# Attention block: K projection moved to the score banks, attention output moved to the head banks, and the per-tile order on PE, ScalarE and VectorE rearranged to match

A Trainium2 kernel in raw Bass, reviewed for correctness before it was run.

## The reference

~~~python
import numpy as np
import jax
import jax.numpy as jnp
def _softmax(x, axis=-1):
    return jax.nn.softmax(x, axis=axis)
def _gelu(x):
    return jax.nn.gelu(x, approximate=True)
def _silu(x):
    return jax.nn.silu(x)
def _sigmoid(x):
    return jax.nn.sigmoid(x)
def _layernorm(x, axis=-1, eps=1e-05):
    m = jnp.mean(x, axis=axis, keepdims=True)
    v = jnp.var(x, axis=axis, keepdims=True)
    return (x - m) / jnp.sqrt(v + eps)
def _scatter_add(tgt, idx, src, axis=0):
    return tgt.at[idx].add(src)
def _segment_sum(src, seg, n):
    return jax.ops.segment_sum(src, seg, n)
kernel_name = 'mk_xattn_ffn_d1_seqx_r8_8bc891'
def setup_inputs(seed: int=0):
    np.random.seed(seed)
    _w = jnp.asarray
    def _rec_inputs():
        import jax
        import jax.numpy as jnp
        _rk = jax.random.key(seed)
        x = -0.0002928 + 1 * jax.random.normal(jax.random.fold_in(_rk, 1), (128, 64, 128), jnp.float32)
        _lenS = 64 - jax.random.randint(jax.random.fold_in(_rk, 7), (128,), 0, max(1, 64 // 4) + 1, jnp.int32)
        _lenS2 = 64 - jax.random.randint(jax.random.fold_in(_rk, 8), (128,), 0, max(1, 64 // 4) + 1, jnp.int32)
        _ctx_1024P = jax.random.normal(jax.random.fold_in(_rk, 11), (128, 16, 128), jnp.float32)
        _ctx_1024c = jax.random.dirichlet(jax.random.fold_in(_rk, 511), 0.3 * jnp.ones((16,), jnp.float32), (128, 64))
        _ctx_1024t = jnp.einsum('bsk,bkd->bsd', _ctx_1024c, _ctx_1024P)
        _ctx_1024t = _ctx_1024t * jax.lax.rsqrt(jnp.mean(jnp.square(_ctx_1024t)) + 1e-12) * 0.953939
        ctx_1024 = -1.39393e-06 + 0.999914 * (_ctx_1024t + 0.3 * jax.random.normal(jax.random.fold_in(_rk, 611), (128, 64, 128), jnp.float32))
        fside_BxSx4_0 = jax.random.uniform(jax.random.fold_in(_rk, 12), (128, 64, 4), jnp.float32, 0.0, 0.999884)
        return (x, ctx_1024, fside_BxSx4_0)
    x, ctx_1024, fside_BxSx4_0 = _rec_inputs()
    def _L0_xattn_setup():
        import jax, jax.numpy as jnp
        import numpy as np
        D_MODEL = 128
        H = 16
        D_K = 64
        D_V = 64
        D_G = D_MODEL // H
        WAVE_LEN = 1000.0
        B = 8
        N = 64
        def box_relational_embedding(boxes, dim_g=D_G):
            x_min, y_min, x_max, y_max = jnp.split(boxes, 4, axis=-1)
            cx = (x_min + x_max) * 0.5
            cy = (y_min + y_max) * 0.5
            w = x_max - x_min + 1.0
            h = y_max - y_min + 1.0
            delta_x = jnp.log(jnp.clip(jnp.abs((cx - jnp.swapaxes(cx, 1, 2)) / w), 0.001, None))
            delta_y = jnp.log(jnp.clip(jnp.abs((cy - jnp.swapaxes(cy, 1, 2)) / h), 0.001, None))
            delta_w = jnp.log(w / jnp.swapaxes(w, 1, 2))
            delta_h = jnp.log(h / jnp.swapaxes(h, 1, 2))
            pos = jnp.stack([delta_x, delta_y, delta_w, delta_h], axis=-1)
            n_freq = dim_g // 8
            feat_range = jnp.arange(n_freq, dtype=jnp.float32)
            dim_mat = 1.0 / WAVE_LEN ** (feat_range / n_freq)
            mul = (100.0 * pos)[..., None] * dim_mat
            b, n = (pos.shape[0], pos.shape[1])
            mul = mul.reshape(b, n, n, 4 * n_freq)
            return jnp.concatenate([jnp.sin(mul), jnp.cos(mul)], axis=-1)
        key = jax.random.key(seed)
        ks = jax.random.split(key, 12)
        s = 0.02
        inp = {'queries': jax.random.normal(ks[0], (B, N, D_MODEL), jnp.float32), 'keys': jax.random.normal(ks[1], (B, N, D_MODEL), jnp.float32), 'values': jax.random.normal(ks[2], (B, N, D_MODEL), jnp.float32), 'boxes': jax.random.uniform(ks[3], (B, N, 4), jnp.float32), 'Wq': jax.random.normal(ks[4], (H * D_K, D_MODEL), jnp.float32) * s, 'bq': jnp.zeros((H * D_K,), jnp.float32), 'Wk': jax.random.normal(ks[5], (H * D_K, D_MODEL), jnp.float32) * s, 'bk': jnp.zeros((H * D_K,), jnp.float32), 'Wv': jax.random.normal(ks[6], (H * D_V, D_MODEL), jnp.float32) * s, 'bv': jnp.zeros((H * D_V,), jnp.float32), 'Wo': jax.random.normal(ks[7], (D_MODEL, H * D_V), jnp.float32) * s, 'bo': jnp.zeros((D_MODEL,), jnp.float32), 'Wg': jax.random.normal(ks[8], (H, D_G), jnp.float32) * s, 'bg': jnp.zeros((H,), jnp.float32)}
        return inp
    _L0_xattn_all = _L0_xattn_setup()
    _L0_xattn_in = {k: v for k, v in _L0_xattn_all.items() if k in ('Wq', 'bq', 'Wk', 'bk', 'Wv', 'bv', 'Wo', 'bo', 'Wg', 'bg')}
    del _L0_xattn_all
    def _L0_ffn_setup():
        import jax, jax.numpy as jnp
        import numpy as np
        H = 128
        I = 4 * H
        E = 8
        K = 2
        B, S = (2, 128)
        STD = 0.02 / np.sqrt(H)
        key = jax.random.key(seed)
        ks = jax.random.split(key, 8)
        x = jax.random.normal(ks[0], (B, S, H), dtype=jnp.float32)
        gate_w = jax.random.normal(ks[1], (H, E), dtype=jnp.float32) * STD
        bias = jnp.zeros((E,), dtype=jnp.float32)
        up_w = jax.random.normal(ks[2], (E, H, I), dtype=jnp.float32) * STD
        up_b = jnp.zeros((E, I), dtype=jnp.float32)
        down_w = jax.random.normal(ks[3], (E, I, H), dtype=jnp.float32) * STD
        down_b = jnp.zeros((E, H), dtype=jnp.float32)
        sw_up = jax.random.normal(ks[4], (H, I), dtype=jnp.float32) * STD
        sb_up = jnp.zeros((I,), dtype=jnp.float32)
        sw_down = jax.random.normal(ks[5], (I, H), dtype=jnp.float32) * STD
        sb_down = jnp.zeros((H,), dtype=jnp.float32)
        return {'x': x, 'gate_w': gate_w, 'bias': bias, 'up_w': up_w, 'up_b': up_b, 'down_w': down_w, 'down_b': down_b, 'sw_up': sw_up, 'sb_up': sb_up, 'sw_down': sw_down, 'sb_down': sb_down}
    _L0_ffn_all = _L0_ffn_setup()
    _L0_ffn_in = {k: v for k, v in _L0_ffn_all.items() if k in ('gate_w', 'bias', 'up_w', 'up_b', 'down_w', 'down_b', 'sw_up', 'sb_up', 'sw_down', 'sb_down')}
    del _L0_ffn_all
    return {'x': x, 'ctx_1024': ctx_1024, 'fside_BxSx4_0': fside_BxSx4_0, 'L0_xattn_Wq': _L0_xattn_in['Wq'], 'L0_xattn_bq': _L0_xattn_in['bq'], 'L0_xattn_Wk': _L0_xattn_in['Wk'], 'L0_xattn_bk': _L0_xattn_in['bk'], 'L0_xattn_Wv': _L0_xattn_in['Wv'], 'L0_xattn_bv': _L0_xattn_in['bv'], 'L0_xattn_Wo': _L0_xattn_in['Wo'], 'L0_xattn_bo': _L0_xattn_in['bo'], 'L0_xattn_Wg': _L0_xattn_in['Wg'], 'L0_xattn_bg': _L0_xattn_in['bg'], 'L0_ffn_gate_w': _L0_ffn_in['gate_w'], 'L0_ffn_bias': _L0_ffn_in['bias'], 'L0_ffn_up_w': _L0_ffn_in['up_w'], 'L0_ffn_up_b': _L0_ffn_in['up_b'], 'L0_ffn_down_w': _L0_ffn_in['down_w'], 'L0_ffn_down_b': _L0_ffn_in['down_b'], 'L0_ffn_sw_up': _L0_ffn_in['sw_up'], 'L0_ffn_sb_up': _L0_ffn_in['sb_up'], 'L0_ffn_sw_down': _L0_ffn_in['sw_down'], 'L0_ffn_sb_down': _L0_ffn_in['sb_down']}
def reference(x, ctx_1024, fside_BxSx4_0, L0_xattn_Wq, L0_xattn_bq, L0_xattn_Wk, L0_xattn_bk, L0_xattn_Wv, L0_xattn_bv, L0_xattn_Wo, L0_xattn_bo, L0_xattn_Wg, L0_xattn_bg, L0_ffn_gate_w, L0_ffn_bias, L0_ffn_up_w, L0_ffn_up_b, L0_ffn_down_w, L0_ffn_down_b, L0_ffn_sw_up, L0_ffn_sb_up, L0_ffn_sw_down, L0_ffn_sb_down):
    import jax
    import jax.numpy as jnp
    def _L0_xattn_ref(queries, keys, values, boxes, Wq, bq, Wk, bk, Wv, bv, Wo, bo, Wg, bg):
        import jax, jax.numpy as jnp
        import numpy as np
        D_MODEL = 128
        H = 16
        D_K = 64
        D_V = 64
        D_G = D_MODEL // H
        WAVE_LEN = 1000.0
        B = 8
        N = 64
        def box_relational_embedding(boxes, dim_g=D_G):
            x_min, y_min, x_max, y_max = jnp.split(boxes, 4, axis=-1)
            cx = (x_min + x_max) * 0.5
            cy = (y_min + y_max) * 0.5
            w = x_max - x_min + 1.0
            h = y_max - y_min + 1.0
            delta_x = jnp.log(jnp.clip(jnp.abs((cx - jnp.swapaxes(cx, 1, 2)) / w), 0.001, None))
            delta_y = jnp.log(jnp.clip(jnp.abs((cy - jnp.swapaxes(cy, 1, 2)) / h), 0.001, None))
            delta_w = jnp.log(w / jnp.swapaxes(w, 1, 2))
            delta_h = jnp.log(h / jnp.swapaxes(h, 1, 2))
            pos = jnp.stack([delta_x, delta_y, delta_w, delta_h], axis=-1)
            n_freq = dim_g // 8
            feat_range = jnp.arange(n_freq, dtype=jnp.float32)
            dim_mat = 1.0 / WAVE_LEN ** (feat_range / n_freq)
            mul = (100.0 * pos)[..., None] * dim_mat
            b, n = (pos.shape[0], pos.shape[1])
            mul = mul.reshape(b, n, n, 4 * n_freq)
            return jnp.concatenate([jnp.sin(mul), jnp.cos(mul)], axis=-1)
        b, nq, _ = queries.shape
        nk = keys.shape[1]
        emb = box_relational_embedding(boxes)
        g = jax.nn.relu(jnp.einsum('bnmd,hd->bhnm', emb, Wg) + bg[None, :, None, None])
        q = (queries @ Wq.T + bq).reshape(b, nq, H, D_K).transpose(0, 2, 1, 3)
        k = (keys @ Wk.T + bk).reshape(b, nk, H, D_K).transpose(0, 2, 1, 3)
        v = (values @ Wv.T + bv).reshape(b, nk, H, D_V).transpose(0, 2, 1, 3)
        a = jnp.einsum('bhqd,bhkd->bhqk', q, k) / jnp.sqrt(jnp.float32(D_K))
        mn = jax.nn.softmax(jnp.log(jnp.clip(g, 1e-06, None)) + a, axis=-1)
        out = jnp.einsum('bhqk,bhkd->bqhd', mn, v).reshape(b, nq, H * D_V)
        return out @ Wo.T + bo
    def _L0_ffn_ref(x, gate_w, bias, up_w, up_b, down_w, down_b, sw_up, sb_up, sw_down, sb_down):
        import jax, jax.numpy as jnp
        import numpy as np
        H = 128
        I = 4 * H
        E = 8
        K = 2
        B, S = (2, 128)
        STD = 0.02 / np.sqrt(H)
        b, s, h = x.shape
        xf = x.reshape(-1, h)
        T = xf.shape[0]
        scores = jax.nn.sigmoid(xf @ gate_w + bias)
        top_scores, top_idx = jax.lax.top_k(scores, K)
        top_scores = top_scores / (jnp.sum(top_scores, axis=-1, keepdims=True) + 1e-06)
        w = jnp.zeros((T, E), dtype=xf.dtype).at[jnp.arange(T)[:, None], top_idx].add(top_scores)
        up = jnp.einsum('th,ehi->tei', xf, up_w) + up_b
        hact = jax.nn.gelu(up, approximate=False)
        eo = jnp.einsum('tei,eih->teh', hact, down_w) + down_b
        combined = jnp.einsum('teh,te->th', eo * 0.1, w)
        shared = (jax.nn.gelu(xf @ sw_up + sb_up, approximate=False) @ sw_down + sb_down) * 0.1
        out = (shared + combined).reshape(b, s, h)
        out = out / (jnp.max(jnp.abs(out), axis=-1, keepdims=True) + 1e-06)
        return out
    x = x + _L0_xattn_ref(_layernorm(x, axis=-1), ctx_1024, ctx_1024, fside_BxSx4_0, L0_xattn_Wq, L0_xattn_bq, L0_xattn_Wk, L0_xattn_bk, L0_xattn_Wv, L0_xattn_bv, L0_xattn_Wo, L0_xattn_bo, L0_xattn_Wg, L0_xattn_bg)
    x = x + _L0_ffn_ref(_layernorm(x, axis=-1), L0_ffn_gate_w, L0_ffn_bias, L0_ffn_up_w, L0_ffn_up_b, L0_ffn_down_w, L0_ffn_down_b, L0_ffn_sw_up, L0_ffn_sb_up, L0_ffn_sw_down, L0_ffn_sb_down)
    return x
_drawn_inputs = setup_inputs
def setup_inputs(seed=0):
    import zlib
    import numpy as np
    out = dict(_drawn_inputs(seed))
    spreads = {'L0_xattn_bq': (0.0, 0.8),
     'L0_xattn_bk': (0.0, 0.8),
     'L0_xattn_bv': (0.0, 0.1),
     'L0_xattn_bo': (0.0, 0.1),
     'L0_xattn_bg': (0.0, 0.1),
     'L0_ffn_bias': (0.0, 0.1),
     'L0_ffn_up_b': (0.0, 0.8),
     'L0_ffn_down_b': (0.0, 0.1),
     'L0_ffn_sb_up': (0.0, 0.8),
     'L0_ffn_sb_down': (0.0, 0.1)}
    factors = {'L0_xattn_Wq': 8.0,
     'L0_xattn_Wk': 8.0,
     'L0_ffn_up_w': 8.0,
     'L0_ffn_down_w': 8.0,
     'L0_ffn_sw_up': 8.0,
     'L0_ffn_sw_down': 7.167}
    for name, (base, spread) in spreads.items():
        noise = np.random.default_rng([zlib.crc32(name.encode()), seed]).standard_normal(out[name].shape)
        drawn = base * np.exp(spread * noise) if base else spread * noise
        out[name] = jnp.asarray(drawn.astype(out[name].dtype))
    for name, factor in factors.items():
        out[name] = (out[name] * factor).astype(out[name].dtype)
    return out
~~~

## The kernel before

This version passed the check below.

Parts that the change does not touch are left out, as marked.

~~~python
from contextlib import ExitStack
from math import pi
import concourse.bass as bass
from concourse import mybir
F32 = mybir.dt.float32
BF16 = mybir.dt.bfloat16
I32 = mybir.dt.int32
U32 = mybir.dt.uint32
ALU = mybir.AluOpType
ACT = mybir.ActivationFunctionType
X = mybir.AxisListType.X
P = 128
S = 64
H = 16
DK = 64
HP = H // 2
NB = 4
Q = 4
U = 2
NF = 8
E = 8
FB = 4
LN_EPS = 1e-5
ROW = P + 1
NOWHERE = 1 << 30
BANK = 512
ROUND = 1.5 * 2.0 ** 23
NO_SIGN = 0x7FFFFFFF
TURNS = 100.0 / (2 * pi)
SIN_SCALE = 6.283185
# ... lines 31 to 53 left out
def setup_block(nc, ctx, w, d):
    ld = ctx.enter_context(nc.semaphore("weights_loaded"))
    brd = ctx.enter_context(nc.semaphore("bias_rows_loaded"))
    hi = ctx.enter_context(nc.semaphore("high_parts"))
    lo = ctx.enter_context(nc.semaphore("low_parts"))
    cst = ctx.enter_context(nc.semaphore("constants_set"))
    spread = ctx.enter_context(nc.semaphore("value_bias_spread"))
    prod = ctx.enter_context(nc.semaphore("value_bias_projected"))
    step = ctx.enter_context(nc.semaphore("bias_split_steps"))
    with ExitStack() as c:
        raw = c.enter_context(nc.sbuf_tensor("raw_weights", [P, 4, H * DK], F32))
        nb = 2 * H * DK + 16 * H
        braw = c.enter_context(nc.sbuf_tensor("raw_bias_rows", [P, nb], F32))
        bpart = c.enter_context(nc.sbuf_tensor("bias_part", [P, nb], BF16))
        bvs = c.enter_context(nc.sbuf_tensor("value_bias_spread_sb", [P, HP, P], F32))
        bvc = c.enter_context(nc.sbuf_tensor("value_bias_cols", [P, HP], F32))
        bob = c.enter_context(nc.sbuf_tensor("out_bias_rows", [P, P], F32))
        yb = c.enter_context(nc.psum_tensor("bias_psum", [P, P], F32))
# ... lines 72 to 83 left out
        def _(act):
            act.wait_ge(ld, 16 * 8)
            for n in range(4):
                act.activation(w["split"][:, n, 0, :], raw[:, n, :], ACT.Copy).then_inc(hi, 1)
        @block.gpsimd
        def _(pool):
            for name in ("qbd", "pbd"):
                pool.memset(w[name][:, :, :], 0.0).then_inc(cst, 1)
            pool.memset(w["ones"][:, :], 1.0).then_inc(cst, 1)
            pool.memset(w["minus_half"][:, :], -0.5).then_inc(cst, 1)
            pool.memset(w["quarter"][:, :], pi / 2).then_inc(cst, 1)
            pool.wait_ge(cst, 5)
        @block.vector
        def _(dve):
            dve.memset(w["brows"][:, :], 0.0).then_inc(step, 1)
            dve.wait_ge(brd, 16)
            for n, row in enumerate((0, 32, 64)):
                dve.wait_ge(step, 1 + 3 * n)
                dve.tensor_copy(bpart[:, :], braw[:, :]).then_inc(step, 1)
                dve.wait_ge(step, 2 + 3 * n)
                dve.tensor_copy(w["brows"][row:row + 1, :], bpart[row:row + 1, :]).then_inc(step, 1)
                dve.tensor_tensor(braw[:, :], braw[:, :], bpart[:, :], ALU.subtract).then_inc(step, 1)
            dve.wait_ge(ld, 16 * 8)
# ... lines 107 to 116 left out
        def _(pe):
            pe.wait_ge(spread, HP)
            for j in range(HP):
                mm = pe.matmul(yb[:, :], bvs[:, j, :], raw[:, 3, j * P:(j + 1) * P],
                               start=(j == 0), stop=(j == HP - 1))
            mm.then_inc(prod, 1)
def relations_block(nc, ctx, w, d, ft, mtab, T):
    G = min(16, T // 2)
    NG = T // G
    def sem(n):
        return ctx.enter_context(nc.semaphore(n))
# ... lines 128 to 134 left out
    with ExitStack() as c:
        def sb(n, s):
            return c.enter_context(nc.sbuf_tensor(n, s, F32))
# ... lines 138 to 145 left out
        ps = c.enter_context(nc.psum_tensor("turn_psum", [P, 2, BANK], F32))
        block = c.enter_context(nc.Block())
        def flat(x):
            return x.rearrange("p g c m -> p (g c m)")
        def tile_pairs(eng, g, body):
# ... lines 151 to 181 left out
        def _(dve):
# ... lines 183 to 193 left out
            def copy_out(k, u, n, first):
# ... lines 195 to 197 left out
                if not first:
                    dve.wait_ge(st_s[0], n * 16)
                dve.tensor_copy(fto[:, 0, :], ps[:, 0, :]).then_inc(out_s[0], 1)
            for g in range(NG):
                u = g % 2
# ... lines 203 to 211 left out
                dve.wait_ge(log_s, g + 1)
                L, W, Fr, A = flat(dist[:, u]), flat(whole[:, :, :, :]), flat(frac[:, :, :, :]), flat(afrac[:, :, :, :])
                dve.tensor_scalar(W, L, TURNS, ROUND, ALU.mult, ALU.add).then_inc(rnd_s, 1)
                dve.wait_ge(rnd_s, 2 * g + 1)
# ... lines 216 to 238 left out
        def _(act):
            def copy_out(k, u, n, first):
# ... lines 241 to 243 left out
                if not first:
                    act.wait_ge(st_s[1], n * 16)
                act.activation(fto[:, 1, :], ps[:, 1, :], ACT.Copy).then_inc(out_s[1], 1)
            for g in range(NG):
                act.wait_ge(clip_s, g + 1)
                act.wait_ge(siz_s, g + 1)
                act.activation(flat(dist[:, g % 2]), flat(dist[:, g % 2]), ACT.Ln).then_inc(log_s, 1)
                fv = feat[:, :, :, :].rearrange("p g m f -> p g f m")
                if g >= 1:
# ... lines 253 to 260 left out
        def _(pe):
            def turn(g, k, wait_out):
# ... lines 263 to 266 left out
                for q in range(NB):
                    mm = pe.transpose(ps[:, u, q * P:(q + 1) * P], row[:, q * P:(q + 1) * P], w["ident"][:, :])
                mm.then_inc(turn_s, 1)
            pe.wait_ge(cos_s, 1)
            for k in range(G):
                turn(0, k, k >= 2)
            with pe.Fori(1, NG) as g:
                pe.wait_ge(cos_s, g + 1)
                for k in range(G):
                    turn(g, k, True)
def attention_block(nc, ctx, w, d, ft, x2d, T):
    sem = lambda n: ctx.enter_context(nc.semaphore(n))
# ... lines 279 to 283 left out
    xT_s, xh_s, xl_s = sem("x_turned"), sem("xT_high"), sem("xT_low")
    q_s, k_s, v_s = sem("q_done"), sem("k_done"), sem("v_done")
    qa, ka, kd, va = sem("q_out"), sem("k_out_act"), sem("k_out_dve"), sem("v_out")
    sc_s, g_s, mx_s, sub_s, exp_s, p_s = sem("scores_done"), sem("gates_done"), sem("row_max"), sem("shifted"), sem("exps"), sem("probs")
    pT_s, pa, pd = sem("probs_turned"), sem("probs_out_act"), sem("probs_out_dve")
    gated, summed, inverted = sem("exps_gated"), sem("exps_summed"), sem("sums_inverted")
    o_s, oh_s, ol_s, y_s, x2_s = (sem(n) for n in ("heads_done", "headsT_high", "headsT_low", "attn_out", "x2_ready"))
    with ExitStack() as c:
        sb = lambda n, s, dt=F32: c.enter_context(nc.sbuf_tensor(n, s, dt))
        xt, xn, xb = sb("x_tile", [P, 2, P]), sb("x_norm", [P, 2, P]), sb("x_plus_bias", [P, 2, P])
        ct, cT = sb("ctxT_tile", [P, 2, P]), sb("ctxT_parts", [P, 2, 2, P], BF16)
        xT = sb("xT_parts", [P, 2, P], BF16)
        fts = sb("feature_tile", [P, 2, BANK])
        st6, mv, var, rs = sb("bn", [P, 2, 6]), sb("mean_var", [P, 2, 2]), sb("var_eps", [P, 2, 1]), sb("rstd", [P, 2, 1])
        kT = sb("kT", [P, H, S])
        z, mx = sb("logits", [P, H, S]), sb("row_maximum", [P, H])
        total, inv = sb("exp_sums", [P, H]), sb("inverse_sums", [P, H])
        oT = sb("headsT_parts", [P, 2, HP, P], BF16)
        x2 = sb("x2_tile", [P, 2, P])
        ps = c.enter_context(nc.psum_tensor("attn_psum", [P, 8, BANK], F32))
        flat = ps[:, :, :].rearrange("p b n -> p (b n)")
        SC = flat[:, 0:2 * BANK].rearrange("p (h k) -> p h k", k=S)
        GA = flat[:, 2 * BANK:4 * BANK]
        XQ = flat[:, 4 * BANK:6 * BANK].rearrange("p (j n) -> p j n", n=P)
        YT = flat[:, 6 * BANK:8 * BANK].rearrange("p (j n) -> p j n", n=P)
        AO = ps[:, 3, 0:P]
        qbd, pbd, v, split = w["qbd"], w["pbd"], w["v"], w["split"]
        block = c.enter_context(nc.Block())
        @block.sync
        def _(sp):
            def loads(t, u, wait_free):
                if wait_free:
                    sp.wait_ge(xb_s, t - 1)
                    sp.wait_ge(xn_s, t - 1)
                    sp.wait_ge(c_s, t - 1)
                sp.dma_start(xt[:, u, :], d["x"][at(t, P), :]).then_inc(x_ld[u], 16)
                sp.dma_start(ct[:, u, :], d["ctxT"][:, at(t, P)]).then_inc(c_ld[u], 16)
                if wait_free:
                    sp.wait_ge(g_s, t - 1)
                sp.dma_start(fts[:, u, :], ft[at(t, 1)].rearrange("t p n -> (t p) n")).then_inc(f_ld[u], 16)
            def body(t, u, i, first, last):
                if not first:
                    sp.wait_ge(x2_s, t)
                    sp.dma_start(x2d[at(t - 1, P), :], x2[:, 1 - u, :]).then_inc(x2_st[1 - u], 16)
                if not (isinstance(t, int) and t + 2 >= T):
                    loads(t + 2, u, True)
            loads(0, 0, False)
            loads(1, 1, False)
            run_pairs(sp, T, body)
            sp.wait_ge(x2_s, T)
            sp.dma_start(x2d[at(T - 1, P), :], x2[:, 1, :]).then_inc(x2_st[1], 16)
            for u in range(2):
                sp.wait_ge(x2_st[u], 16 * (T // 2))
        @block.gpsimd
        def _(pool):
            def prepare(t, u, i):
# ... lines 340 to 348 left out
                pool.wait_ge(c_ld[u], 16 * (i + 1))
                if not (isinstance(t, int) and t < 2):
                    pool.wait_ge(v_s, t - 1)
                hold(pool, held_pool)
                pool.tensor_copy(cT[:, u, 0, :], ct[:, u, :]).then_inc(ch_s, 1)
                pool.wait_ge(ch_s, t + 1)
                pool.tensor_tensor(cT[:, u, 1, :], ct[:, u, :], cT[:, u, 0, :], ALU.subtract).then_inc(c_s, 1)
                if not (isinstance(t, int) and t < 2):
                    pool.wait_ge(x2_s, t - 1)
                pool.tensor_tensor(xb[:, u, :], xt[:, u, :], w["ybias"][:, :], ALU.add).then_inc(xb_s, 1)
            def body(t, u, i, first, last):
                if not last:
                    if not first:
                        pool.wait_ge(xT_s, t)
                    prepare(t + 1, 1 - u, i + u)
            prepare(0, 0, 0)
            run_pairs(pool, T, body)
        @block.vector
        def _(dve):
            def norm_stats(t, u, i):
                dve.wait_ge(x_ld[u], 16 * (i + 1))
                dve.bn_stats(st6[:, u, :], xt[:, u, :]).then_inc(stats, 1)
                dve.wait_ge(stats, 2 * t + 1)
                hold(dve, held_dve)
                dve.bn_aggr(mv[:, u, :], st6[:, u, :]).then_inc(stats, 1)
            def low_xT(t):
                dve.wait_ge(xh_s, t + 1)
                dve.tensor_tensor(xT[:, 1, :], XQ[:, 0, :], xT[:, 0, :], ALU.subtract).then_inc(xl_s, 1)
            def k_out(t):
                dve.wait_ge(k_s, t + 1)
                for b in range(2):
                    ins = dve.tensor_copy(kT[b * S:(b + 1) * S, 1:H:2, :], XQ[S:P, :, b * S:(b + 1) * S])
                ins.then_inc(kd, 1)
            def low_oT(t):
                dve.wait_ge(oh_s, t + 1)
                dve.tensor_tensor(oT[:, 1, :, :], YT, oT[:, 0, :, :], ALU.subtract).then_inc(ol_s, 1)
            def add_out(t, u, i):
                dve.wait_ge(y_s, t + 1)
                dve.wait_ge(xb_s, t + 1)
                if not (isinstance(t, int) and t < 2):
                    dve.wait_ge(x2_st[u], 16 * i)
                dve.tensor_tensor(x2[:, u, :], AO, xb[:, u, :], ALU.add).then_inc(x2_s, 1)
            norm_stats(0, 0, 0)
            low_xT(0)
            k_out(0)
            def body(t, u, i, first, last):
                if not last:
                    if not first:
                        dve.wait_ge(xn_s, t)
                    norm_stats(t + 1, 1 - u, i + u)
                if not first:
                    low_oT(t - 1)
                dve.wait_ge(sc_s, t + 1)
                dve.tensor_reduce(mx[:, :], SC, X, ALU.max).then_inc(mx_s, 1)
                dve.wait_ge(mx_s, t + 1)
                dve.tensor_tensor(z[:, :, :], SC, mx[:, :].unsqueeze(2).to_broadcast([P, H, S]), ALU.subtract).then_inc(sub_s, 1)
                if not last:
                    low_xT(t + 1)
                if not first:
                    add_out(t - 1, 1 - u, i - 1 + u)
                dve.wait_ge(exp_s, t + 1)
                dve.wait_ge(g_s, t + 1)
                dve.scalar_tensor_tensor(z[:, :, :], GA.rearrange("p (m h) -> p h m", h=H), 1e-6, z[:, :, :],
                                         ALU.max, ALU.mult).then_inc(gated, 1)
                dve.wait_ge(gated, t + 1)
                dve.tensor_reduce(total[:, :], z[:, :, :], X, ALU.add).then_inc(summed, 1)
                dve.wait_ge(summed, t + 1)
                dve.reciprocal(inv[:, :], total[:, :]).then_inc(inverted, 1)
                dve.wait_ge(inverted, t + 1)
                dve.tensor_tensor(z[:, :, :], z[:, :, :], inv[:, :].unsqueeze(2).to_broadcast([P, H, S]), ALU.mult).then_inc(p_s, 1)
                dve.wait_ge(pT_s, t + 1)
                for b in range(2):
                    ins = dve.tensor_copy(pbd[b * S:(b + 1) * S, 1:H:2, b * S:(b + 1) * S], YT[S:P, :, b * S:(b + 1) * S])
                ins.then_inc(pd, 1)
                if not last:
                    k_out(t + 1)
            run_pairs(dve, T, body)
            low_oT(T - 1)
            add_out(T - 1, 1, T // 2 - 1)
        @block.scalar
        def _(act):
            def high_xT(t):
                act.wait_ge(xT_s, t + 1)
                act.activation(xT[:, 0, :], XQ[:, 0, :], ACT.Copy).then_inc(xh_s, 1)
            def out_halves(done, out, src, dst, t, wide, halves):
                act.wait_ge(done, t + 1)
                for half in range(halves):
                    for b in range(2):
                        cols = slice(b * S, (b + 1) * S)
                        to = dst[b * S:(b + 1) * S, half:H:2, cols if wide else slice(0, S)]
                        ins = act.activation(to, src[half * S:(half + 1) * S, :, cols], ACT.Copy)
                ins.then_inc(out, 1)
            def v_out(t):
                act.wait_ge(v_s, t + 1)
                act.activation(v[:, :, :], XQ.rearrange("p j (e n) -> p (j e) n", e=2), ACT.Copy).then_inc(va, 1)
            def high_oT(t):
                act.wait_ge(o_s, t + 1)
                act.activation(oT[:, 0, :, :], YT, ACT.Copy).then_inc(oh_s, 1)
            high_xT(0)
            out_halves(q_s, qa, XQ, qbd, 0, True, 2)
            out_halves(k_s, ka, XQ, kT, 0, False, 1)
            v_out(0)
            def body(t, u, i, first, last):
                if not last:
                    high_xT(t + 1)
                act.wait_ge(sub_s, t + 1)
                act.activation(z[:, :, :], z[:, :, :], ACT.Exp, scale=DK ** -0.5).then_inc(exp_s, 1)
                if not last:
                    out_halves(q_s, qa, XQ, qbd, t + 1, True, 2)
                out_halves(pT_s, pa, YT, pbd, t, True, 1)
                if not last:
                    out_halves(k_s, ka, XQ, kT, t + 1, False, 1)
                    v_out(t + 1)
                high_oT(t)
            run_pairs(act, T, body)
        @block.tensor
        def _(pe):
            def x_turn(t, u):
                pe.wait_ge(xn_s, t + 1)
                pe.transpose(XQ[:, 0, :], xn[:, u, :], w["ident"][:, :]).then_inc(xT_s, 1)
            def project(n, parts, done):
                for j in range(HP):
                    cols = slice(j * P, (j + 1) * P)
                    pe.matmul(XQ[:, j, :], w["brows"][:, n * H * DK + j * P:n * H * DK + (j + 1) * P], w["ones"][:, :], start=True, stop=False)
                    pe.matmul(XQ[:, j, :], split[:, n, 0, cols], parts[0], start=False, stop=False)
                    pe.matmul(XQ[:, j, :], split[:, n, 0, cols], parts[1], start=False, stop=False)
                    mm = pe.matmul(XQ[:, j, :], split[:, n, 1, cols], parts[0], start=False, stop=True)
                mm.then_inc(done, 1)
            def q_proj(t):
                pe.wait_ge(xl_s, t + 1)
                project(0, (xT[:, 0, :], xT[:, 1, :]), q_s)
            def k_proj(t, u):
                pe.wait_ge(c_s, t + 1)
                pe.wait_ge(qa, t + 1)
                project(1, (cT[:, u, 0, :], cT[:, u, 1, :]), k_s)
            def v_proj(t, u):
                pe.wait_ge(ka, t + 1)
                pe.wait_ge(kd, t + 1)
                for half in range(2):
                    out = flat[:, (4 + half) * BANK:(5 + half) * BANK]
                    cols = slice(half * BANK, (half + 1) * BANK)
                    pe.matmul(out, cT[:, u, 0, :], split[:, 2, 0, cols], start=True, stop=False)
                    pe.matmul(out, cT[:, u, 0, :], split[:, 2, 1, cols], start=False, stop=False)
                    mm = pe.matmul(out, cT[:, u, 1, :], split[:, 2, 0, cols], start=False, stop=True)
                mm.then_inc(v_s, 1)
            def out_proj(t):
                pe.wait_ge(ol_s, t + 1)
                for j in range(HP):
                    cols = slice(j * P, (j + 1) * P)
                    pe.matmul(AO, oT[:, 0, j, :], split[:, 3, 0, cols], start=(j == 0), stop=False)
                    pe.matmul(AO, oT[:, 0, j, :], split[:, 3, 1, cols], start=False, stop=False)
                    mm = pe.matmul(AO, oT[:, 1, j, :], split[:, 3, 0, cols], start=False, stop=(j == HP - 1))
                mm.then_inc(y_s, 1)
            x_turn(0, 0)
            q_proj(0)
            k_proj(0, 0)
            v_proj(0, 0)
            def body(t, u, i, first, last):
                pe.wait_ge(qa, t + 1)
                pe.wait_ge(ka, t + 1)
                pe.wait_ge(kd, t + 1)
                for h in range(H):
                    mm = pe.matmul(SC[:, h, :], qbd[:, h, :], kT[:, h, :], start=True, stop=True)
                mm.then_inc(sc_s, 1)
                if not first:
                    out_proj(t - 1)
                if not last:
                    pe.wait_ge(va, t + 1)
                    x_turn(t + 1, 1 - u)
                pe.wait_ge(f_ld[u], 16 * (i + 1))
                for q in range(NB):
                    if q == 2 and not first:
                        pe.wait_ge(x2_s, t)
                    out = GA[:, q * 16 * H:(q + 1) * 16 * H]
                    pe.matmul(out, w["ones"][:, :], w["brows"][:, 2 * H * DK:], start=True, stop=False)
                    mm = pe.matmul(out, fts[:, u, q * P:(q + 1) * P], w["kron"][:, :], start=False, stop=True)
                mm.then_inc(g_s, 1)
                if not last:
                    q_proj(t + 1)
                pe.wait_ge(p_s, t + 1)
                if not first:
                    pe.wait_ge(ol_s, t)
                zf = z[:, :, :].rearrange("p h k -> p (h k)")
                for j in range(HP):
                    mm = pe.transpose(YT[:, j, :], zf[:, j * P:(j + 1) * P], w["ident"][:, :])
                mm.then_inc(pT_s, 1)
                if not last:
                    k_proj(t + 1, 1 - u)
                pe.wait_ge(pa, t + 1)
                pe.wait_ge(pd, t + 1)
                for h in range(H):
                    half = slice(h % 2 * DK, (h % 2 + 1) * DK)
                    mm = pe.matmul(YT[half, h // 2, :], v[:, h, :], pbd[:, h, :], start=True, stop=True)
                mm.then_inc(o_s, 1)
                if not last:
                    v_proj(t + 1, 1 - u)
            run_pairs(pe, T, body)
            out_proj(T - 1)
def norm_block(nc, ctx, w, d, x2d, T):
    C = T // Q
    def sem(n):
        return ctx.enter_context(nc.semaphore(n))
    ld = [sem("n_x2_loaded0"), sem("n_x2_loaded1")]
    cst, stats, agg_s, var_s, rstd_s, xn_s = (sem(n) for n in (
        "n_constants", "n_stats", "n_means", "n_variance", "n_rstd", "n_normed"))
    xT_s, xe_s, xh_s, xl_s, pr_s, num_s, row_s = (sem(n) for n in (
        "n_turned", "n_turned_out", "n_high", "n_low", "n_scored", "n_logits_out", "n_rows_kept"))
    held_dve, held_pool = sem("n_held_dve"), sem("n_held_pool")
    rows, x2, xnT = w["rows"], w["x2"], w["xnT"]
    with ExitStack() as c_:
        def sb(n, s, dt=F32):
            return c_.enter_context(nc.sbuf_tensor(n, s, dt))
        st6, mv = sb("n_bn", [P, 2, Q, 6]), sb("n_mv", [P, 2, Q, 2])
        var, rs, xT = sb("n_var", [P, 2, Q]), sb("n_rs", [P, 2, Q]), sb("n_xT", [P, 2, Q * P])
        xn = sb("n_xn", [P, 2, Q, P])
        gw = sb("gate_weights", [P, E])
        ps = c_.enter_context(nc.psum_tensor("n_psum", [P, 2, Q * P], F32))
        pr = c_.enter_context(nc.psum_tensor("n_scores_psum", [P, T * E], F32))
        block = c_.enter_context(nc.Block())
        @block.sync
        def _(sp):
            sp.dma_start(gw[:, :], d["gate_w"]).then_inc(cst, 16)
            def body(c, u, i, first, last):
                if not (isinstance(c, int) and c < 2):
                    sp.wait_ge(ld[u], 16 * i)
                sp.dma_start(x2[:, at(c, Q), :],
# ... lines 575 to 577 left out
        def _(dve):
            def statistics(c, u, i):
                dve.wait_ge(ld[u], 16 * (i + 1))
                if not (isinstance(c, int) and c < 2):
                    dve.wait_ge(xn_s, c - 1)
                for q in range(Q):
                    ins = dve.bn_stats(st6[:, u, q, :], tile_of(x2, c, q))
                ins.then_inc(stats, 1)
                dve.wait_ge(stats, c + 1)
                hold(dve, held_dve)
                for q in range(Q):
                    ins = dve.bn_aggr(mv[:, u, q, :], st6[:, u, q, :])
                ins.then_inc(agg_s, 1)
            def low(c, u):
                dve.wait_ge(xh_s, c + 1)
                cols = at(c, Q * P)
                dve.tensor_tensor(xnT[:, 1, cols], ps[:, u, :], xnT[:, 0, cols], ALU.subtract).then_inc(xl_s, 1)
            statistics(0, 0, 0)
            def body(c, u, i, first, last):
                if not last:
                    statistics(c + 1, 1 - u, i + u)
                dve.wait_ge(rstd_s, c + 1)
                if not (isinstance(c, int) and c < 2):
                    dve.wait_ge(xT_s, c - 1)
                    dve.wait_ge(row_s, c - 1)
                for q in range(Q):
                    ins = dve.tensor_scalar(xn[:, u, q, :], tile_of(x2, c, q), mv[:, u, q, 0:1], rs[:, u, q:q + 1],
                                            ALU.subtract, ALU.mult)
                ins.then_inc(xn_s, 1)
                if not first:
                    low(c - 1, 1 - u)
# ... lines 609 to 614 left out
        def _(pool):
            def body(c, u, i, first, last):
                pool.wait_ge(agg_s, c + 1)
                if not (isinstance(c, int) and c < 2):
                    pool.wait_ge(xn_s, c - 1)
                hold(pool, held_pool)
# ... lines 621 to 634 left out
        def _(act):
            def body(c, u, i, first, last):
                act.wait_ge(xT_s, c + 1)
                if not (isinstance(c, int) and c < 2):
                    act.wait_ge(pr_s, c - 1)
                act.activation(xT[:, u, :], ps[:, u, :], ACT.Copy).then_inc(xe_s, 1)
                act.activation(xnT[:, 0, at(c, Q * P)], ps[:, u, :], ACT.Copy).then_inc(xh_s, 1)
            run_pairs(act, C, body)
        @block.tensor
        def _(pe):
            def turn(c, u):
                pe.wait_ge(xn_s, c + 1)
                if not (isinstance(c, int) and c < 2):
                    pe.wait_ge(xl_s, c - 1)
                    pe.wait_ge(xe_s, c - 1)
                for q in range(Q):
                    mm = pe.transpose(ps[:, u, q * P:(q + 1) * P], xn[:, u, q, :], w["ident"][:, :])
                mm.then_inc(xT_s, 1)
            pe.wait_ge(cst, 16)
            turn(0, 0)
            def body(c, u, i, first, last):
# ... lines 656 to 658 left out
                for q in range(Q):
                    cols = slice((c * Q + q) * E, (c * Q + q + 1) * E) if isinstance(c, int) else bass.ds(c * (Q * E) + q * E, E)
                    mm = pe.matmul(pr[:, cols], xT[:, u, q * P:(q + 1) * P], gw[:, :], start=True, stop=True)
                mm.then_inc(pr_s, 1)
            run_pairs(pe, C, body)
def dispatch_block(nc, ctx, w, d, gates, counts, T):
    CAP = (T + U) * P
    def sem(n):
        return ctx.enter_context(nc.semaphore(n))
    cst, step_s, sig_s, mask_s, rank_s, zero_s = (sem(n) for n in (
        "d_constants", "d_steps", "d_sigmoid", "d_mask", "d_ranked", "d_zeros"))
    with ExitStack() as c:
        def sb(n, s, dt=F32):
            return c.enter_context(nc.sbuf_tensor(n, s, dt))
# ... lines 673 to 679 left out
        pq = c.enter_context(nc.psum_tensor("d_rank_psum", [P, 2, T * E], F32))
# ... lines 681 to 697 left out
        def _(dve):
            n = 0
            def step(ins):
                nonlocal n
                ins.then_inc(step_s, 1)
                n += 1
                dve.wait_ge(step_s, n)
# ... lines 705 to 738 left out
        def _(pe):
# ... lines 740 to 742 left out
            pe.matmul(pq[:, 0, :], before[:, :], flat, start=True, stop=True)
            pe.matmul(pq[:, 1, :], w["ones"][:, :], flat, start=True, stop=True).then_inc(rank_s, 1)
def expert_weights_block(nc, ctx, w, d):
    def sem(n):
        return ctx.enter_context(nc.semaphore(n))
    ld, hi, lo = [sem("w_loaded0"), sem("w_loaded1")], sem("w_high"), sem("w_low")
    bias = sem("w_bias")
    NE = E + 1
    with ExitStack() as c:
        raw = c.enter_context(nc.sbuf_tensor("w_raw", [P, 2, 2 * FB * P], F32))
# ... lines 753 to 775 left out
def routed_block(nc, ctx, w, d, slots, counts, results, T):
    N = 2 * T // U + E
    WAYS = 8
    CAP = (T + U) * P
    def sem(n):
        return ctx.enter_context(nc.semaphore(n))
# ... lines 782 to 786 left out
    with ExitStack() as c:
        def sb(n, s, dt=F32):
            return c.enter_context(nc.sbuf_tensor(n, s, dt))
# ... lines 790 to 799 left out
        ps = c.enter_context(nc.psum_tensor("e_psum", [P, 2, BANK], F32))
        ph = c.enter_context(nc.psum_tensor("e_up_psum", [P, 2, FB, U * P], F32))
        pd = c.enter_context(nc.psum_tensor("e_down_psum", [P, 2, BANK], F32))
        block = c.enter_context(nc.Block())
        STEPS = 18
# ... lines 805 to 831 left out
        def _(dve):
            n = 0
            def step(ins):
                nonlocal n
                ins.then_inc(step_s, 1)
                n += 1
                dve.wait_ge(step_s, n)
# ... lines 839 to 862 left out
            def x_parts(t, q, i):
# ... lines 864 to 868 left out
                dve.wait_ge(xh_s, t + 1)
                dve.tensor_tensor(xT[:, u, 1, :], ps[:, u, 0:U * P], xT[:, u, 0, :], ALU.subtract).then_inc(xl_s, 1)
            def result(t, q, i):
                e = dve.value_load(per_unit(exp_i, t), min_val=0, max_val=E)
# ... lines 873 to 904 left out
        def _(act):
            act.wait_ge(step_s, STEPS)
            def high_x(t, u):
                act.wait_ge(xT_s, t + 1)
                if not (isinstance(t, int) and t < 2):
                    act.wait_ge(up_s, t - 1)
                act.activation(xT[:, u, 0, :], ps[:, u, 0:U * P], ACT.Copy).then_inc(xh_s, 1)
            high_x(0, 0)
            def body(t, q, i, first, last):
# ... lines 914 to 920 left out
                for j in range(FB):
                    ins = act.activation(hid[:, u, j, :], ph[:, u, j, :], ACT.Gelu,
                                         bias=w["up_bias"][:, bass.ds(e, 1), j:j + 1].rearrange("p e j -> p (e j)"))
                ins.then_inc(gl_s, 1)
            run_tiles(act, N, WAYS, body)
        @block.tensor
        def _(pe):
            pe.wait_ge(step_s, STEPS)
            def turn(t, q, i):
# ... lines 930 to 933 left out
                for k in range(U):
                    mm = pe.transpose(ps[:, u, k * P:(k + 1) * P], xr[:, q, k, 0:P], w["ident"][:, :])
                mm.then_inc(xT_s, 1)
            def expert(t):
                return pe.value_load(per_unit(exp_i, t), min_val=0, max_val=E)
            def part(k, e, n, size):
                return w["experts"][:, k, bass.ds(e, 1), n:n + size].rearrange("p e n -> p (e n)")
            def up_proj(t, u, e):
# ... lines 942 to 944 left out
                for j in range(FB):
                    pe.matmul(ph[:, u, j, :], part(0, e, j * P, P), xT[:, u, 0, :], start=True, stop=False)
                    pe.matmul(ph[:, u, j, :], part(0, e, j * P, P), xT[:, u, 1, :], start=False, stop=False)
                    mm = pe.matmul(ph[:, u, j, :], part(1, e, j * P, P), xT[:, u, 0, :], start=False, stop=True)
                mm.then_inc(up_s, 1)
            def down_proj(t, q, e):
                u = q % 2
# ... lines 952 to 954 left out
                for k in range(U):
                    toks, own = slice(k * P, (k + 1) * P), pd[:, u, k * P:(k + 1) * P]
                    for j in range(FB):
# ... lines 958 to 960 left out
                        mm = pe.matmul(own, hidp[:, q % 4, 1, j, toks], hi, start=False, stop=(j == FB - 1))
                mm.then_inc(dn_s, 1)
            turn(0, 0, 0)
            def body(t, q, i, first, last):
# ... lines 965 to 973 left out
def shared_block(nc, ctx, w, d, slots, T):
    C = T // Q
    def sem(n):
        return ctx.enter_context(nc.semaphore(n))
# ... lines 978 to 983 left out
    with ExitStack() as c_:
        def sb(n, s, dt=F32):
            return c_.enter_context(nc.sbuf_tensor(n, s, dt))
# ... lines 987 to 989 left out
        ph = c_.enter_context(nc.psum_tensor("s_up_psum", [P, FB, Q * P], F32))
        pd = c_.enter_context(nc.psum_tensor("s_down_psum", [P, 2, Q * P], F32))
# ... lines 992 to 1009 left out
        def _(act):
            def body(c, u, i, first, last):
                if not (isinstance(c, int) and c < 2):
                    act.wait_ge(sent[u], 16 * 2 * Q * i)
                for k in range(2):
                    ins = act.activation(row[:, u, :, k, 0:P], rows[:, at(c, Q), :], ACT.Copy)
                ins.then_inc(row_s, 1)
                for j in range(FB):
                    act.wait_ge(up_s, c * FB + j + 1)
# ... lines 1019 to 1046 left out
        def _(pe):
            def down_proj(c, u):
# ... lines 1049 to 1051 left out
                for q in range(Q):
                    toks, own = slice(q * P, (q + 1) * P), pd[:, u, q * P:(q + 1) * P]
                    for j in range(FB):
# ... lines 1055 to 1058 left out
                        mm = pe.matmul(own, hidp[:, u, 1, j, toks], hi, start=False, stop=(j == FB - 1))
                mm.then_inc(dn_s, 1)
            def body(c, u, i, first, last):
                toks = at(c, Q * P)
                for j in range(FB):
# ... lines 1064 to 1068 left out
                    pe.matmul(ph[:, j, :], hi, xnT[:, 1, toks], start=False, stop=False)
                    pe.matmul(ph[:, j, :], lo, xnT[:, 0, toks], start=False, stop=True).then_inc(up_s, 1)
                if not first:
                    down_proj(c - 1, 1 - u)
            run_pairs(pe, C, body)
            down_proj(C - 1, 1)
def combine_block(nc, ctx, w, d, results, gates, out, T):
    C = T // Q
    def sem(n):
        return ctx.enter_context(nc.semaphore(n))
    ld, st = ([sem(f"c_{n}{u}") for u in range(2)] for n in ("results_loaded", "out_stored"))
    a_s, b_s, top_s, fin = (sem(n) for n in ("c_first_added", "c_second_added", "c_top_steps", "c_final"))
    with ExitStack() as c_:
        def sb(n, s, dt=F32):
            return c_.enter_context(nc.sbuf_tensor(n, s, dt))
# ... lines 1084 to 1105 left out
        def _(dve):
            def finish(c, u, i):
# ... lines 1108 to 1110 left out
                for q in range(Q):
                    ins = dve.scalar_tensor_tensor(o[:, u, q, :], acc[:, u, q, :], top[:, u, q:q + 1], tile_of(w["x2"], c, q),
                                                   ALU.mult, ALU.add)
                ins.then_inc(fin, 1)
            def body(c, u, i, first, last):
                def gate(q, k):
# ... lines 1117 to 1122 left out
                for q in range(Q):
                    ins = dve.scalar_tensor_tensor(acc[:, u, q, :], res[:, u, q, 0, :], gate(q, 0), tile_of(w["shared"], c, q), ALU.mult, ALU.add)
                ins.then_inc(a_s, 1)
                dve.wait_ge(a_s, c + 1)
                for q in range(Q):
                    ins = dve.scalar_tensor_tensor(acc[:, u, q, :], res[:, u, q, 1, :], gate(q, 1), acc[:, u, q, :], ALU.mult, ALU.add)
                ins.then_inc(b_s, 1)
                dve.wait_ge(b_s, c + 1)
                dve.tensor_reduce(top[:, u, :], acc[:, u, :, :], X, ALU.max, apply_absolute_value=True).then_inc(top_s, 1)
                if not first:
                    finish(c - 1, 1 - u, i - 1 + u)
# ... lines 1134 to 1139 left out
def build(nc, a, out, T):
    with ExitStack() as ctx:
        def keep(n, s, dt=F32, stack=ctx):
            return stack.enter_context(nc.sbuf_tensor(n, s, dt))
        def scratch(n, s, dt=F32):
            return nc.dram_tensor(n, s, dt).ap()
# ... lines 1146 to 1181 left out
def kernel(**inputs):
# ... lines 1183 to 1191 left out
    lay = {
# ... lines 1193 to 1197 left out
        "bias_rows": bf([g["bq"], g["bk"], np.tile(g["bg"], 16)]),
# ... lines 1199 to 1209 left out
    for n, v in lay.items():
        arrays["in_" + n] = np.ascontiguousarray(v)
        a[n] = nc.dram_tensor("in_" + n, v.shape, F32, kind="ExternalInput").ap()
    out = nc.dram_tensor("out", (tokens, P), F32, kind="ExternalOutput").ap()
# ... lines 1214 to 1217 left out
~~~

## The change

The change gives the K projection its own PSUM window, `KP`, over the score banks 0-1, so that it no longer queues behind the Q projection in `XQ`. `AO` moves from bank 3 to bank 6, which frees the gate banks from waiting on the previous tile's residual add. With those two links cut, PE can issue K for the next tile before the softmax finishes and V before the heads, and ScalarE and VectorE drain K earlier. The waits are rewritten for the new sharing: `sub_s` before K, `x2_s` before the probability transposes, `o_s` before `v` is overwritten.

~~~diff
--- before.py
+++ after.py
@@ -305,9 +305,10 @@
         SC = flat[:, 0:2 * BANK].rearrange("p (h k) -> p h k", k=S)
         GA = flat[:, 2 * BANK:4 * BANK]
         XQ = flat[:, 4 * BANK:6 * BANK].rearrange("p (j n) -> p j n", n=P)
         YT = flat[:, 6 * BANK:8 * BANK].rearrange("p (j n) -> p j n", n=P)
-        AO = ps[:, 3, 0:P]
+        KP = flat[:, 0:2 * BANK].rearrange("p (j n) -> p j n", n=P)
+        AO = ps[:, 6, 0:P]
         qbd, pbd, v, split = w["qbd"], w["pbd"], w["v"], w["split"]
         block = c.enter_context(nc.Block())
         @block.sync
         def _(sp):
@@ -376,9 +377,9 @@
                 dve.tensor_tensor(xT[:, 1, :], XQ[:, 0, :], xT[:, 0, :], ALU.subtract).then_inc(xl_s, 1)
             def k_out(t):
                 dve.wait_ge(k_s, t + 1)
                 for b in range(2):
-                    ins = dve.tensor_copy(kT[b * S:(b + 1) * S, 1:H:2, :], XQ[S:P, :, b * S:(b + 1) * S])
+                    ins = dve.tensor_copy(kT[b * S:(b + 1) * S, 1:H:2, :], KP[S:P, :, b * S:(b + 1) * S])
                 ins.then_inc(kd, 1)
             def low_oT(t):
                 dve.wait_ge(oh_s, t + 1)
                 dve.tensor_tensor(oT[:, 1, :, :], YT, oT[:, 0, :, :], ALU.subtract).then_inc(ol_s, 1)
@@ -415,14 +416,14 @@
                 dve.wait_ge(summed, t + 1)
                 dve.reciprocal(inv[:, :], total[:, :]).then_inc(inverted, 1)
                 dve.wait_ge(inverted, t + 1)
                 dve.tensor_tensor(z[:, :, :], z[:, :, :], inv[:, :].unsqueeze(2).to_broadcast([P, H, S]), ALU.mult).then_inc(p_s, 1)
+                if not last:
+                    k_out(t + 1)
                 dve.wait_ge(pT_s, t + 1)
                 for b in range(2):
                     ins = dve.tensor_copy(pbd[b * S:(b + 1) * S, 1:H:2, b * S:(b + 1) * S], YT[S:P, :, b * S:(b + 1) * S])
                 ins.then_inc(pd, 1)
-                if not last:
-                    k_out(t + 1)
             run_pairs(dve, T, body)
             low_oT(T - 1)
             add_out(T - 1, 1, T // 2 - 1)
         @block.scalar
@@ -439,52 +440,54 @@
                         ins = act.activation(to, src[half * S:(half + 1) * S, :, cols], ACT.Copy)
                 ins.then_inc(out, 1)
             def v_out(t):
                 act.wait_ge(v_s, t + 1)
+                if not (isinstance(t, int) and t < 1):
+                    act.wait_ge(o_s, t)
                 act.activation(v[:, :, :], XQ.rearrange("p j (e n) -> p (j e) n", e=2), ACT.Copy).then_inc(va, 1)
             def high_oT(t):
                 act.wait_ge(o_s, t + 1)
                 act.activation(oT[:, 0, :, :], YT, ACT.Copy).then_inc(oh_s, 1)
             high_xT(0)
             out_halves(q_s, qa, XQ, qbd, 0, True, 2)
-            out_halves(k_s, ka, XQ, kT, 0, False, 1)
+            out_halves(k_s, ka, KP, kT, 0, False, 1)
             v_out(0)
             def body(t, u, i, first, last):
                 if not last:
                     high_xT(t + 1)
                 act.wait_ge(sub_s, t + 1)
                 act.activation(z[:, :, :], z[:, :, :], ACT.Exp, scale=DK ** -0.5).then_inc(exp_s, 1)
                 if not last:
                     out_halves(q_s, qa, XQ, qbd, t + 1, True, 2)
+                    out_halves(k_s, ka, KP, kT, t + 1, False, 1)
                 out_halves(pT_s, pa, YT, pbd, t, True, 1)
-                if not last:
-                    out_halves(k_s, ka, XQ, kT, t + 1, False, 1)
+                high_oT(t)
+                if not last:
                     v_out(t + 1)
-                high_oT(t)
             run_pairs(act, T, body)
         @block.tensor
         def _(pe):
             def x_turn(t, u):
                 pe.wait_ge(xn_s, t + 1)
                 pe.transpose(XQ[:, 0, :], xn[:, u, :], w["ident"][:, :]).then_inc(xT_s, 1)
-            def project(n, parts, done):
+            def project(n, parts, done, out):
                 for j in range(HP):
                     cols = slice(j * P, (j + 1) * P)
-                    pe.matmul(XQ[:, j, :], w["brows"][:, n * H * DK + j * P:n * H * DK + (j + 1) * P], w["ones"][:, :], start=True, stop=False)
-                    pe.matmul(XQ[:, j, :], split[:, n, 0, cols], parts[0], start=False, stop=False)
-                    pe.matmul(XQ[:, j, :], split[:, n, 0, cols], parts[1], start=False, stop=False)
-                    mm = pe.matmul(XQ[:, j, :], split[:, n, 1, cols], parts[0], start=False, stop=True)
+                    pe.matmul(out[:, j, :], w["brows"][:, n * H * DK + j * P:n * H * DK + (j + 1) * P], w["ones"][:, :], start=True, stop=False)
+                    pe.matmul(out[:, j, :], split[:, n, 0, cols], parts[0], start=False, stop=False)
+                    pe.matmul(out[:, j, :], split[:, n, 0, cols], parts[1], start=False, stop=False)
+                    mm = pe.matmul(out[:, j, :], split[:, n, 1, cols], parts[0], start=False, stop=True)
                 mm.then_inc(done, 1)
             def q_proj(t):
                 pe.wait_ge(xl_s, t + 1)
-                project(0, (xT[:, 0, :], xT[:, 1, :]), q_s)
+                project(0, (xT[:, 0, :], xT[:, 1, :]), q_s, XQ)
             def k_proj(t, u):
                 pe.wait_ge(c_s, t + 1)
+                if not (isinstance(t, int) and t < 1):
+                    pe.wait_ge(sub_s, t)
+                project(1, (cT[:, u, 0, :], cT[:, u, 1, :]), k_s, KP)
+            def v_proj(t, u):
                 pe.wait_ge(qa, t + 1)
-                project(1, (cT[:, u, 0, :], cT[:, u, 1, :]), k_s)
-            def v_proj(t, u):
-                pe.wait_ge(ka, t + 1)
-                pe.wait_ge(kd, t + 1)
                 for half in range(2):
                     out = flat[:, (4 + half) * BANK:(5 + half) * BANK]
                     cols = slice(half * BANK, (half + 1) * BANK)
                     pe.matmul(out, cT[:, u, 0, :], split[:, 2, 0, cols], start=True, stop=False)
@@ -516,33 +519,31 @@
                     pe.wait_ge(va, t + 1)
                     x_turn(t + 1, 1 - u)
                 pe.wait_ge(f_ld[u], 16 * (i + 1))
                 for q in range(NB):
-                    if q == 2 and not first:
-                        pe.wait_ge(x2_s, t)
                     out = GA[:, q * 16 * H:(q + 1) * 16 * H]
                     pe.matmul(out, w["ones"][:, :], w["brows"][:, 2 * H * DK:], start=True, stop=False)
                     mm = pe.matmul(out, fts[:, u, q * P:(q + 1) * P], w["kron"][:, :], start=False, stop=True)
                 mm.then_inc(g_s, 1)
                 if not last:
                     q_proj(t + 1)
+                    k_proj(t + 1, 1 - u)
                 pe.wait_ge(p_s, t + 1)
                 if not first:
-                    pe.wait_ge(ol_s, t)
+                    pe.wait_ge(x2_s, t)
                 zf = z[:, :, :].rearrange("p h k -> p (h k)")
                 for j in range(HP):
                     mm = pe.transpose(YT[:, j, :], zf[:, j * P:(j + 1) * P], w["ident"][:, :])
                 mm.then_inc(pT_s, 1)
                 if not last:
-                    k_proj(t + 1, 1 - u)
+                    v_proj(t + 1, 1 - u)
                 pe.wait_ge(pa, t + 1)
                 pe.wait_ge(pd, t + 1)
+                pe.wait_ge(va, t + 1)
                 for h in range(H):
                     half = slice(h % 2 * DK, (h % 2 + 1) * DK)
                     mm = pe.matmul(YT[half, h // 2, :], v[:, h, :], pbd[:, h, :], start=True, stop=True)
                 mm.then_inc(o_s, 1)
-                if not last:
-                    v_proj(t + 1, 1 - u)
             run_pairs(pe, T, body)
             out_proj(T - 1)
 def norm_block(nc, ctx, w, d, x2d, T):
     C = T // Q
~~~

## The check

The check is the build for the chip, then a run in the instruction-level simulator with its race detector on. The run must end, and the outputs must be finite and agree with the reference within bounds. The ways it can end:

A. it passes
B. a data race: two accesses to the same memory (SBUF, PSUM or DRAM) that nothing orders, a PSUM bank conflict among them
C. a semaphore race: a wait that different increments can meet, or an increment or clear that is not ordered with a wait and can change what the wait sees
D. deadlock or hang: instructions wait on each other for ever, whether the build finds the cycle, the simulator stops, or the run times out
E. NaN or inf turns up in an output or on the way
F. wrong values: finite, but they differ from the reference by more than the check allows
G. a read of memory that was never written or still holds another tile's data, or an access out of bounds
H. the build refuses the kernel: no space, an operand or instruction that the hardware rules do not allow, or a check of the builder such as low-precision accumulation
I. the chip stops the program with an error

## The review, before the run

Each PSUM bank pair is traced through one trip of tile t, then SBUF reuse, the order of waits, and the ends of the loop.

**Banks 0-1 (`SC` and `KP`), the place that deserves the least trust.**
- PE writes scores(t). VectorE reads them in `tensor_reduce`, waits on `mx_s`, reads them again in the subtract, and raises `sub_s` to t+1.
- `k_proj(t+1)` runs `pe.wait_ge(sub_s, t)` with its own t, which is t+1. Both reads have therefore finished before K overwrites the scores.
- ScalarE never reads `SC`; its Exp works on `z`.
- K is drained by ScalarE on rows 0-63 and by VectorE on `KP[S:P]`, after `k_s` reaches t+2. These are different quadrants, the same split that `XQ` had before.
- scores(t+1) waits for `qa`, `ka` and `kd` at t+2. The ring is closed.

**Banks 6-7 (`YT` and `AO`).**
- heads(t-1) are read by `high_oT`, then by `low_oT`, which waits on `oh_s`. `out_proj(t-1)` waits on `ol_s`, so both readers are done before `AO` is cleared and written.
- The accumulation in `AO` runs uninterrupted from `j == 0` to `j == HP - 1`. Its first start flag clears bits in bank 6 only, as the Trainium skill page on PSUM describes, and nothing else is accumulating there.
- `add_out(t-1)` reads `AO` and raises `x2_s` to t. The transposes of tile t now run `pe.wait_ge(x2_s, t)` first.
- That wait also implies `ol_s`, because `y_s` came after it.

**Banks 4-5 (`XQ`).** The order is x_turn, high and low parts, q_proj after `xl_s`, ScalarE drain, `v_proj` after `qa`, `v_out`, and the next x_turn after `va`. K no longer lives here, so dropping `ka` and `kd` from `v_proj` is right.

**Banks 2-3 (`GA`).** `AO` has left, so the `q == 2` wait is not needed. gates(t+1) follows PE's wait for `p_s` at t+1, which comes after the gated read.

**SBUF.**
- `v`: heads(t) now comes after `v_proj(t+1)` in PE order, so `v_s` no longer protects it. `v_out(t+1)` adds `act.wait_ge(o_s, t)`, that is t+1, which covers heads(t). The heads wait for `va` at t+1, also in the last tile.
- `kT` and `qbd`: both writers pass `sc_s` or `sub_s` for tile t before overwriting.
- `cT`: `v_proj(t+1)` relies on the `c_s` wait in the preceding `k_proj(t+1)`. Pool refills a slot only after `v_s`, and V still follows K.
- `pbd`, `z` and `oT`: `pT_s`, `p_s` and `o_s` still order these.

**Deadlock.**
- VectorE in body(t) raises `p_s`, then waits in `k_out(t+1)` for `k_s` at t+2.
- PE issues `k_proj(t+1)` before it waits on `p_s`. It needs only `xl_s`, `c_s` and `sub_s`, all raised earlier in the trip.
- ScalarE waits for q, k, pT, o, v, which is PE's issue order except that heads come after V. V needs only `qa`, and heads need `pa`, `pd` and the previous `va`.
- Pool's `x2_s` wait comes after it has raised `c_s`. From Pool, `add_out(t-1)` needs only the older `xb_s`. No cycle is found.

**Ends of the loop and counts.**
- `k_proj(0)` and `v_out(0)` skip their new waits through `isinstance(t, int) and t < 1`.
- Every semaphore used in the new waits still rises by one per tile from one engine.
- In tile T-1, PE needs `va` at T, given by `v_out(T-1)` in body(T-2). The trailing `out_proj(T-1)` waits on `ol_s`.

**Shapes and numerics.** `KP` has the same rearrangement as `XQ`. The products and their accumulation order within each group are unchanged. `AO` is 128 fp32 columns inside one bank.

What remains is helper code that is left out (`run_pairs`, `hold`), which the change does not touch.

Chances: A 93%, B 3%, C 0.5%, D 1.5%, E 0.3%, F 1%, G 0.3%, H 0.3%, I 0.1%.

Forecast: A.

## The result

The version passed the check.

## Which parts matter

Each of these was run through the same check:

- the change without its part at lines 528 to 544 (from `pe.wait_ge(p_s, t + 1)`) of the kernel before: passed the check

## Why

The version passed, and so did a run in which one part of the change was put back. The printed code accounts for both.

**Banks 0-1, now shared by `SC` and `KP`.** `k_proj(t+1)` must not overwrite scores that VectorE still reads. The explicit guard is `pe.wait_ge(sub_s, t)`, which asks for t+1 when called for tile t+1. `q_proj` stands just before it on PE and waits for `xl_s` at t+2. VectorE raises that in `low_xT(t + 1)`, after the subtract in its own order. The guard is therefore backed by a second chain. In the other direction, the next scores wait on `qa`, `ka` and `kd`, so both halves of `KP` are drained first.

**Bank 6, now shared by `YT` and `AO`.** `out_proj(t-1)` waits on `ol_s`, which follows `oh_s`, so both reads of the heads are finished before `AO` is written. The residual add must then read `AO` before the transposes of tile t overwrite it. The change adds `pe.wait_ge(x2_s, t)` for this.

The run with lines 528 to 544 left as before still had `pe.wait_ge(ol_s, t)` there, and it passed. The reason is the wait just before it, `pe.wait_ge(p_s, t + 1)`. On VectorE `add_out(t - 1, ...)` comes before the final multiply that raises `p_s`, so that wait already covers the add. The restored lines also lack `pe.wait_ge(va, t + 1)` before the heads. ScalarE runs `v_out(t)` before the drain that raises `pa` for tile t, so the `pa` wait covers `v` there, in the last tile too.

**Bank 3.** Dropping the `q == 2` wait is safe only because `AO` moved. Had `AO` stayed in bank 3, gates(t) would write there with no wait covering `add_out(t-1)`. That is a race (not run).

**`v`.** V for t+1 is now projected before heads(t) read the old `v`. ScalarE runs `high_oT(t)` first, whose `act.wait_ge(o_s, t + 1)` already covers those heads. The new `act.wait_ge(o_s, t)` in `v_out` asks for the same count. With `v_out` before `high_oT`, as in the old order, that new wait would have been the only protection (not run).

**Progress.** On ScalarE the K drain, a wait on `k_s`, stands before the drain that raises `pa`. VectorE likewise has `k_out(t + 1)` before `pd`. On PE `k_proj(t + 1)` stands before `pe.wait_ge(pa, t + 1)`. If `k_proj` had stood after that wait, PE would wait for `pa` from ScalarE while ScalarE waited for `k_s` from PE (not run). The restored order has `k_proj` after the transposes but still before the `pa` wait, so it is free of this cycle too.

**What the runs leave open.** The part was restored as a whole, so no run isolates `x2_s`, the `va` wait before the heads, or the moves of K and V. The added `k_proj` sits at the front edge of that part. It is read here as removed with it, since otherwise K would be projected twice per tile. No run tests the new `sub_s` and `o_s` waits by themselves. Nothing shown measures whether the new order is faster.

## On a chip

The pass leaves open how the chip behaves when ScalarE reads rows 0-63 and VectorE rows 64-127 of the same `KP` banks at once. The Trainium skill's page "PSUM — Partial Sum Buffer" reports that different quadrants of one bank ran clean on trn2. No chip run or timing of this kernel is shown.

## The review in hindsight

The forecast was right. The deciding step was following each PSUM bank pair around a full trip, then checking that PE issues K before any wait that depends on K being drained: "PE issues `k_proj(t+1)` before it waits on `p_s`."

The steps quoted here hold, but one question is missing. The review presents the new waits as what orders the accesses, as in "The transposes of tile t now run `pe.wait_ge(x2_s, t)` first". It did not ask whether an older wait already gave that order. On VectorE `add_out` precedes the multiply that raises `p_s`, and PE waits on `p_s` just before.

The same holds for `v`. The review credits the added `o_s` wait, although `high_oT(t)` directly ahead waits for the same count. `sub_s` is likewise implied through `xl_s`. Reading VectorE's and ScalarE's program order beside each wait would have shown all three before any run. With the `va` wait checked the same way against `pa`, it would also have pointed to the old PE section passing.

## What to carry to other kernels

When a buffer moves to another PSUM bank, list every reader and writer of both the old and the new bank, and find the wait that closes each pair on different engines that shares a quadrant. Ask also whether an older wait, together with the other engine's program order, already closes it: in the run that kept the old wait, `p_s` covers the residual add. That reasoning is about instructions in one compute engine's in-order queue; the issue order of DMAs does not order their completion. When drains are reordered on several engines, check that each producer still stands before any wait its drainer delays.
